# A change to a kernel

A Trainium2 kernel in raw Bass. Each change is traced through the code before it is run; then its result is given, and at the end why.

## The inputs

From the reference program:

~~~python
kernel_name = 'mk_adaln_attn_ffn_d1_seqx_r4_c9ca4f'
~~~

The reference program's inputs, by name, type and shape:

~~~text
x: float32 [4, 512, 512]
fside_BxSxS_0: float32 [4, 512, 512]
cond_512: float32 [4, 128]
L0_cond_w: float32 [512]
L0_cond_u: float32 [512]
L0_attn_ln1_g: float32 [512]
L0_attn_ln1_b: float32 [512]
L0_attn_ln2_g: float32 [512]
L0_attn_ln2_b: float32 [512]
L0_attn_tm_w: float32 [512]
L0_attn_tm_u: float32 [512]
L0_attn_tm_mu_r: float32 [512]
L0_attn_tm_mu_k: float32 [512]
L0_attn_tm_mu_v: float32 [512]
L0_attn_tm_Wr: float32 [512, 512]
L0_attn_tm_Wk: float32 [512, 512]
L0_attn_tm_Wv: float32 [512, 512]
L0_attn_tm_Wout: float32 [512, 512]
L0_attn_cm_mu_r: float32 [512]
L0_attn_cm_mu_k: float32 [512]
L0_attn_cm_Wr: float32 [512, 512]
L0_attn_cm_Wk: float32 [512, 512]
L0_attn_cm_Wv: float32 [512, 512]
L0_cond2_w: float32 [512]
L0_cond2_u: float32 [512]
L0_ffn_gate_w: float32 [32, 512]
L0_ffn_gate_bias: float32 [32]
L0_ffn_fc1_w: float32 [256, 512]
L0_ffn_fc2_w: float32 [512, 256]
L0_ffn_w1: float32 [32, 256, 256]
L0_ffn_w2: float32 [32, 256, 256]
L0_ffn_shared_up_w: float32 [1024, 512]
L0_ffn_shared_down_w: float32 [512, 1024]
~~~

## The kernel

This version passes the check below. Parts that the changes do not touch are left out, as marked.

~~~python
import math
from contextlib import ExitStack
import concourse.bass as bass
from concourse import mybir
F32 = mybir.dt.float32
ALU = mybir.AluOpType
ACT = mybir.ActivationFunctionType
AX = mybir.AxisListType
P = 128
VECTORS = ['cond_w', 'cond2_w', 'cond_u', 'cond2_u', 'tm_u', 'ln1_g', 'ln1_b', 'ln2_g', 'ln2_b',
           'mu_r', 'mu_k', 'mu_v', 'cm_mu_r', 'cm_mu_k']
SQUARES = ['Wr', 'Wk', 'Wv', 'Wout', 'cWr', 'cWk', 'cWv']
KEY_CAP = 30.0
DEN_FLOOR = 1e-8
LN_EPS = 1e-5
ROUTED_SCALE = 2.5
GATE_SHIFT = -math.log(1e-8)
class Steps:
    def __init__(self, eng, sem):
        self.eng, self.sem, self.base, self.n = eng, sem, 0, 0
    def did(self, instruction):
        instruction.then_inc(self.sem, 1)
        self.n += 1
    def wait(self):
        self.eng.wait_ge(self.sem, self.base + self.n)
    def rebase(self, base):
        self.base, self.n = base, 0
def build(nc, A):
    B, C, T = A['xT'].shape
    K = C // P
    E = A['gateT'].shape[1]
    LAT = A['fc1T'].shape[1]
    KL = LAT // P
    INTER = A['w1T'].shape[2]
    KI = INTER // P
    SH = A['upT'].shape[1]
    KS = SH // P
    TT = T // P
    NT = B * TT
    G = 4
    EG = E // G
    TOPG, TOPK = 2, 8
    SLOT_BLOCKS = -(-((B * T * TOPK + E * (P - 1)) // P) // 4) * 4
    assert T == 512 and C == 512 and B == 4 and K == 4
    ROW = LAT + 24
    AT_W, AT_POS, AT_TOKEN = LAT, LAT + TOPK, LAT + 2 * TOPK
    RING = 4
    slots_in = nc.dram_tensor("slots_in", [SLOT_BLOCKS, P, ROW], F32).ap()
    sums = [nc.dram_tensor(f"sums{r}", [B * T + P, LAT], F32).ap() for r in range(RING)]
    xs_dram = nc.dram_tensor("xs_scratch", [B, C, T], F32).ap()
    ctx = ExitStack()
    with ctx:
        limit = 212800 // 4
        arena = ctx.enter_context(nc.sbuf_tensor("arena", [P, limit], F32))
        psum = ctx.enter_context(nc.psum_tensor("banks", [P, 8, 512], F32))
# ... lines 56 to 67 left out
        def sem(name):
            return ctx.enter_context(nc.semaphore(name))
# ... lines 70 to 83 left out
        MIXES = ['mu_r', 'mu_k', 'mu_v', 'cm_mu_r', 'cm_mu_k']
        mix_columns = place(3, len(MIXES), K)
        MUG, RESTG, FIRSTB = (mix_columns[:, n] for n in range(3))
        XN = place(B, K, T)
        kept = top[0]
        W = {n: place(K, C) for n in SQUARES}
        H = place(K, T)
        MR, MK, MV = (place(K, T) for _ in range(3))
        NR, NK = (place(K, T) for _ in range(2))
        PROD = place(K, T)
        R2S = place(K, T)
        K2S = MK
        vec = R2S[:, 0, 0:len(VECTORS) * K].rearrange("p (v k) -> p v k", k=K)
        SIGS = place(2, T)
        SRt, SKt = SIGS[:, 0], SIGS[:, 1]
        XA = place(K, T)
        XF = place(K, T)
        RS, TMP = (place(T) for _ in range(2))
        decay, scratch32 = (TMP[:, n * 32:n * 32 + 2 * K * B].rearrange("p (w k b) -> p w k b", w=2, k=K) for n in range(2))
        def side(b, m):
            if isinstance(b, int) and b == B - 1:
                return XA[:, 2 + m] if m < 2 else SIGS[:, m - 2]
            if m < 2:
                return Q2[:, m]
            return XA[:, m - 2] if isinstance(b, int) and b == B - 2 else NK[:, m - 2]
        def side_made(b, m):
            if isinstance(b, int) and b >= B - 2:
                return 8 * (B - 1) + K * (b - B + 2) + m + 1
            return 8 * (b + 1) + ORDER.index((1, m)) + 1
        def direct(b):
            return isinstance(b, int) and b >= B - 2
        def xs_out(b, m):
            return XS[:, b, m] if direct(b) else side(b, m)
        at_keys = top[0]
        KV = place(2, T)
        EK, EV = (place(T) for _ in range(2))
        EU = place(2, T)
        EUV = place(T)
        F = place(2, 2, T)
        INV = place(T)
        Q2 = place(2, T)
        ZROW = place(ROW)
        ZEROS, ZEROED = 20, 2 * RING
        RKV = ((0, 1, 2), (3, 4, 7))
        O_BANK = (0, 1, 3, 4)
        def mix_banks(b):
            if isinstance(b, int) and b == B - 1:
                return dict(k2=(3, 4, 0, 1), r2=(7, 2, 3, 4), v2=(0, 1, 7, 2))
            return dict(k2=(0, 1, 3, 4), r2=(2, 7, 0, 1), v2=(3, 4, 2, 7))
        def V(name, k):
            return vec[:, VECTORS.index(name), k:k + 1]
        DECAY = psum[:, 6, 0:2 * K * B].rearrange("p (w k b) -> p w k b", w=2, k=K)
        STAT = psum[:, 5, :]
        def dcol_of(table, it):
            return table[:, it['w'], it['k'], bass.ds(it['b'], 1)]
        def column(table, name, k):
            return table[:, MIXES.index(name), k:k + 1]
        def mixed(which):
            return (MIXES[:3], (MR, MK, MV)) if which == 1 else (MIXES[:2:-1], (NK, NR))
        def squares(which, b):
            return MR if which == 1 and not (isinstance(b, int) and b == 1) else NR
        def bank(n):
            return psum[:, n, :]
        S = {n: sem(n) for n in '''
            params_loaded ones_ready cond_summed cond_ready rest_ready log_exp columns_ready
            keys_clipped keys_exp bonus_exp ev_ready euv_ready fwd_done bwd_done den_ready num_ready inv_ready scaled_by_inv fin_done
            gates_ready
            k_loaded0 k_loaded1
            first_x_loaded xa_loaded sigx_ready y_tile
            z1_ready sq1_ready mean1_done var1_done rs1_ready norm1_ready own1_ready mix1_ready
            z2_ready sq2_ready mean2_done var2_done rs2_ready norm2_ready own2_ready mix2_ready mix_columns shifts_ready
            r_mm k_mm v_mm o_mm r2_mm k2_mm v2_mm
            r_evac k_evac v_evac o_evac r2_evac k2_evac k2_ready v2_evac
            xf_loaded x_summed
            xnew_ready xnew_sig xs_ready xs_stored0 xs_stored1
            dve_step act_step sp_settled
            up_loaded down_loaded down_step fg_loaded bias_loaded fg_mm logits_copied rows_copied sig_ready
            selected ranked routed ident_ready slots_zeroed sums_zeroed zero_ready scattered
            weighed up_mm up_relu up_ready down_mm down_evac w1_loaded w2_loaded
            xg_loaded0 xg_loaded1 xg_loaded2 xg_loaded3 meta_ready
            t1_mm xT_copied m1_mm h_relu h_ready t2_mm hT_copied m2_mm y_copied
            combined yT_mm yT_ready fc2_loaded fc2_mm out_ready out_stored0
            '''.split()}
        w_loaded = {n: sem("loaded_" + n) for n in SQUARES}
        xs_in = [sem(f"xs_in{b}") for b in range(B - 2)]
        y_added = [sem(f"y_added{r}") for r in range(RING)]
        sums_loaded = [[sem(f"sums_loaded{b}_{r}") for r in range(RING)] for b in range(B)]
        def item(i, half, b, k, w, par):
            return dict(i=i, half=half, b=b, k=k, w=w, par=par, prev=None)
        first_items = [item(k, k // 2, 0, k, 0, k % 2) for k in range(K)]
        ORDER = [(1, 0)] + [(0, k) for k in range(K)] + [(1, k) for k in range(1, K)]
        def body_items(b):
            return [item(8 * b + j, 4 * b + j // 2, b - 1 if w else b + 1, k, w, j % 2)
                    for j, (w, k) in enumerate(ORDER)]
        second_items = [item(K + k, (K + k) // 2, 1, k, 0, k % 2) for k in range(K)]
        last_items = [item(8 * (B - 1) + j, 4 * (B - 1) + j // 2, B - 2 + j // K, j % K, 1, j % 2) for j in range(8)]
        def view(dram, b):
            return dram[b].rearrange("(k p) t -> p k t", p=P)
        NB = SLOT_BLOCKS
        NP = NB // 2
        top[0] = kept
        W1 = place(E, KL, INTER)
        top[0] = kept
        XS = place(B, K, T)
        UPW = place(K, SH)
        DOWNW = place(KS, C)
        assert top[0] == kept + E * KL * INTER
        region2 = top[0]
        W2 = place(E, KI, LAT)
        end2 = top[0]
        top[0] = region2
        place(8)
        FG = place(K, LAT + E)
        BIAS = place(E)
        SC = place(NT, E)
        assert top[0] <= region2 + K * T
        SB, SEL, EQ, PRE, RM, CW = (place(NT, E) for _ in range(6))
        M8 = place(NT * G, 8)
        GS, GM, OFF = (place(NT, G) for _ in range(3))
        RK, RE = (place(NT, G, G) for _ in range(2))
        LOWER = place(G, G)
        T8 = place(NT, 8)
        CNT, TOT = (place(NT) for _ in range(2))
        COL, INC = (place(E, NT) for _ in range(2))
        RM2 = place(E, NT)
        MANY = place(E, NT)
        NBK, ENDB, START = (place(E) for _ in range(3))
        EBL = place(NB, E)
        EQ3 = arena[:, top[0] - NB * E:top[0] - NB * E + NT * TOPK * E]\
            .rearrange("p (n j e) -> p n j e", n=NT, j=TOPK)
        EBF = place(NB)
        STRICT = place(P)
        JCOL = place(NT)
        ICOL = place(NB)
        assert top[0] <= end2, (top[0], end2)
        top[0] = kept
        YB = place(B, RING, TT, LAT)
        assert top[0] <= region2
        top[0] = region2
        YL = place(2, KL, T)
        YR = place(NT, LAT)
        assert top[0] <= end2
        top[0] = end2
        HS = place(KS, T)
# ... lines 228 to 230 left out
        XLR = place(NT, ROW)
        rings_end = top[0]
        IDENT = place(P)
        POS = place(NT, TOPK)
        POSU = POS.bitcast(mybir.dt.uint32)
        TOKEN = place(NT)
        SLOT = place(NB)
        EB = place(NB)
        EBU = EB.bitcast(mybir.dt.uint32)
        DEST = place(NB)
        DESTU = DEST.bitcast(mybir.dt.uint32)
        WS = place(NB)
        EQW = place(2, 2, TOPK)
        FC2 = place(KL, C)
        DOWNT = place(2, C)
        after = top[0]
        top[0] = end2
        XTB = place(2, 2, KL, P)
        HB = place(2, 2, INTER)
        HTB = place(2, 2, KI, P)
        assert top[0] <= hs_end
        YO = place(4, 2, LAT)
        assert top[0] >= hs_end
        XGB = place(4, 2, ROW)
        assert top[0] <= rings_end
        top[0] = after
        def ld(sp, dst, name):
            return sp.dma_start(dst, A[name].rearrange("(k p) d -> p k d", p=P))
        def pair(dram, i):
            return dram[bass.ds(2 * i, 2)].rearrange("c p d -> p c d")
        def xg_load(sp, i, q, h):
            if not (isinstance(i, int) and i < 4):
                sp.wait_ge(S['t1_mm'], i - 3)
                sp.wait_ge(S['meta_ready'], i - 3)
                sp.sem_inc(S['sp_settled'], 1)
            sp.dma_start(XGB[:, q], pair(slots_in, i)).then_inc(S[f'xg_loaded{q}'], 16)
        def stored(b):
            return 16 * (2 * b + 3)
        def front_done(eng):
            for q in range(2):
                eng.wait_ge(S[f'xs_stored{q}'], stored(B - 3))
            eng.wait_ge(S['xs_ready'], 4 * B)
        def part2_early_sp(sp, bs):
            if 0 in bs:
                sp.wait_ge(S['v_mm'], 4 * B)
                ld(sp, FG[:, :, 0:LAT], 'fc1T').then_inc(S['fg_loaded'], 16)
                ld(sp, FG[:, :, LAT:], 'gateT').then_inc(S['fg_loaded'], 16)
                sp.dma_start(BIAS, A['bias'].partition_broadcast(P)).then_inc(S['bias_loaded'], 16)
            for q in range(2):
                sp.wait_ge(S[f'xs_stored{q}'], stored(bs[-1]))
            for b in bs:
                sp.dma_start(XS[:, b], view(xs_dram, b)).then_inc(xs_in[b], 16)
        def part2_sp(sp):
            front_done(sp)
# ... lines 285 to 293 left out
            def load_w2(n):
                sp.dma_start(W2[:, n * quarter:(n + 1) * quarter], w2[:, n * quarter:(n + 1) * quarter])\
                  .then_inc(S['w2_loaded'], 16)
            def load_w1(e, n):
                sp.dma_start(W1[:, e:e + n], w1[:, e:e + n]).then_inc(S['w1_loaded'], 16)
# ... lines 299 to 320 left out
            def load_sums(b, r):
                sp.dma_start(YB[:, b, r], sums[r][b * T:(b + 1) * T].rearrange("(n p) d -> p n d", p=P))\
                  .then_inc(sums_loaded[b][r], 16)
# ... lines 324 to 331 left out
            for b in range(B):
                for m in range(K):
                    sp.wait_ge(S['out_ready'], 4 * b + m + 1)
                    sp.dma_start(view(A['out'], b)[:, m, :], XN[:, b, m]).then_inc(S['out_stored0'], 16)
            sp.wait_ge(S['out_stored0'], 16 * B * K)
        def reached(g):
            groups = NT * TOPK // 4
            order = [of for of, _ in stream()]
            first = len(order) // 6
            done = order[:first + (len(order) - first - 2) * g // groups]
            return done.count('up'), done.count('down')
        def part3_pool(pool):
            front_done(pool)
            pool.wait_ge(S['v2_mm'], 4 * B)
            pool.memset(IDENT, 0.0)
            pool.memset(STRICT, 1.0).then_inc(S['ident_ready'], 1)
            pool.wait_ge(S['ident_ready'], 1)
            pool.affine_select(out=IDENT, in_=IDENT, compare_op=ALU.not_equal, fill=1.0, base=0,
                               pattern=[[-1, P]], channel_multiplier=1)
            pool.affine_select(out=STRICT, in_=STRICT, compare_op=ALU.is_gt, fill=0.0, base=0,
                               pattern=[[1, P]], channel_multiplier=-1)
            pool.iota(JCOL, pattern=[[P, NT]], base=0, channel_multiplier=0, allow_small_or_imprecise_dtypes=True)
            pool.iota(TOKEN, pattern=[[P, NT]], base=0, channel_multiplier=1, allow_small_or_imprecise_dtypes=True)
            pool.iota(SLOT, pattern=[[P, NB]], base=1, channel_multiplier=1, allow_small_or_imprecise_dtypes=True)
            pool.iota(ICOL, pattern=[[1, NB]], base=0, channel_multiplier=0,
                      allow_small_or_imprecise_dtypes=True).then_inc(S['ident_ready'], 1)
            pool.wait_ge(S['routed'], 1)
            pool.wait_ge(S['rows_copied'], NT)
            pool.wait_ge(S['slots_zeroed'], 16 * ZEROS)
            rows_in = slots_in.rearrange("i p d -> (i p) d")
            for n in range(NT):
                if n % TT == 0:
                    pool.wait_ge(S['weighed'], n // TT + 1)
                for j in range(TOPK):
                    if j % 4 == 0:
                        ups, downs = reached((n * TOPK + j) // 4)
                        pool.wait_ge(S['up_mm'], ups)
                        if downs % KS:
                            pool.wait_ge(S['down_step'], (KS - 1) * (downs // KS) + downs % KS)
                        elif downs:
                            pool.wait_ge(S['down_mm'], K * (downs // KS))
                    pool.indirect_dma_start(rows_in, bass.IndirectOffsetOnAxis(ap=POSU[:, n, j:j + 1], axis=0),
                                            XLR[:, n], None).then_inc(S['scattered'], 16)
            pool.wait_ge(S['scattered'], 16 * TOPK * NT)
            pool.wait_ge(S['sums_zeroed'], 16 * ZEROED)
            for i in range(NP):
                pool.wait_ge(S['y_copied'], i + 1)
                pool.wait_ge(S['meta_ready'], i + 1)
                for c in range(2):
                    g = 2 * i + c
                    if g >= RING:
                        pool.wait_ge(y_added[g % RING], 16 * (g // RING))
                    pool.indirect_dma_start(sums[g % RING], bass.IndirectOffsetOnAxis(ap=DESTU[:, g:g + 1], axis=0),
                                            YO[:, i % 4, c], None, compute_op=ALU.add)\
                        .then_inc(y_added[g % RING], 16)
        DOWN_BANK = (2, 3, 4, 7)
        LAG = KS - 2
        def stream():
            for n in range(KS * B + LAG):
                if n < KS * B:
                    yield 'up', n
                if n >= LAG:
                    yield 'down', n - LAG
        EARLY = NT - TT
        AHEAD = EARLY - 3
        FG_BANK = [(3, 4, 0, 1, 7, 2)[n % 6] if n < AHEAD else (5, 6, 3, 4, 7, 2, 5)[n - AHEAD] for n in range(NT)]
# ... lines 398 to 418 left out
        def logits(act, tiles):
            for n in tiles:
                act.wait_ge(S['fg_mm'], n + 1)
                act.activation(SC[:, n], bank(FG_BANK[n])[:, LAT:LAT + E], ACT.Copy).then_inc(S['logits_copied'], 1)
        def rows(dve, tiles):
            for n in tiles:
                dve.wait_ge(S['logits_copied'], n + 1)
                dve.tensor_copy(XLR[:, n, 0:LAT], bank(FG_BANK[n])[:, 0:LAT]).then_inc(S['rows_copied'], 1)
        def part2_pe(pe):
            def product(out, w, x, m, kt):
                for k in range(kt):
                    ins = pe.matmul(out, w[:, k, m * P:(m + 1) * P], x[k], start=(k == 0), stop=(k == kt - 1))
                return ins
            def up(n):
                b, m = divmod(n, KS)
                if n == 0:
                    pe.wait_ge(S['up_loaded'], 16)
                if m == 0 and b < B - 2:
                    pe.wait_ge(xs_in[b], 16)
                if n >= 2:
                    pe.wait_ge(S['up_relu'], n - 1)
                product(bank(n % 2), UPW, [XS[:, b, k] for k in range(K)], m, K).then_inc(S['up_mm'], 1)
# ... lines 441 to 455 left out
            def ranks():
                pe.wait_ge(S['selected'], 1)
                pe.wait_ge(S['ident_ready'], 2)
                pe.matmul(bank(5), STRICT, SEL.rearrange("p n e -> p (n e)"), start=True, stop=True)
                pe.matmul(bank(6), ones, SEL.rearrange("p n e -> p (n e)"), start=True, stop=True)\
                  .then_inc(S['ranked'], 1)
# ... lines 462 to 470 left out
            def experts(i):
                return [nc.values_load(EBU[0:1, bass.ds(2 * i + c, 1)], engines=(mybir.EngineType.PE,), min_val=0,
                                       max_val=E - 1, skip_runtime_bounds_check_because="the routing caps it")
                        for c in range(2)]
# ... lines 475 to 483 left out
            def m1(i, q, h, e):
                pe.wait_ge(S['xT_copied'], i + 1)
                if not (isinstance(i, int) and i < 2):
                    pe.wait_ge(S['h_relu'], i - 1)
                for c in range(2):
                    for k in range(KL):
                        ins = pe.matmul(bank(2 + q % 2)[:, c * INTER:(c + 1) * INTER], XTB[:, q % 2, c, k],
                                        W1[:, bass.ds(e[c], 1), k].rearrange("p o i -> p (o i)"),
                                        start=(k == 0), stop=(k == KL - 1))
                ins.then_inc(S['m1_mm'], 1)
# ... lines 494 to 502 left out
            def m2(i, q, h, e):
                pe.wait_ge(S['hT_copied'], i + 1)
                if not (isinstance(i, int) and i < 2):
                    pe.wait_ge(S['y_copied'], i - 1)
                for c in range(2):
                    for k in range(KI):
                        ins = pe.matmul(bank(6 + q % 2)[:, c * LAT:(c + 1) * LAT], HTB[:, q % 2, c, k],
                                        W2[:, bass.ds(e[c], 1), k].rearrange("p o i -> p (o i)"),
                                        start=(k == 0), stop=(k == KI - 1))
                ins.then_inc(S['m2_mm'], 1)
# ... lines 513 to 515 left out
                    def at(f, d, *more):
                        f(4 * h + q + d, (q + d) % 4, h + (q + d) // 4, *more)
# ... lines 518 to 585 left out
            def relu(i, q, h):
                act.wait_ge(S['m1_mm'], i + 1)
                if not (isinstance(i, int) and i < 2):
                    act.wait_ge(S['t2_mm'], i - 1)
                act.activation(HB[:, q % 2].rearrange("p c i -> p (c i)"), bank(2 + q % 2), ACT.Relu)\
                   .then_inc(S['h_relu'], 1)
            def hT(i, q, h):
                act.wait_ge(S['t2_mm'], i + 1)
                if not (isinstance(i, int) and i < 2):
                    act.wait_ge(S['m2_mm'], i - 1)
                act.activation(HTB[:, q % 2].rearrange("p c k s -> p (c k s)"), bank(4 + q % 2), ACT.Copy)\
                   .then_inc(S['hT_copied'], 1)
            def result(i, q, h):
                act.wait_ge(S['m2_mm'], i + 1)
                if not (isinstance(i, int) and i < 4):
                    for c in range(2):
                        act.wait_ge(y_added[(2 * q + c) % RING], 32 * h + 16 * (q // 2) - 16)
                act.activation(YO[:, q].rearrange("p c d -> p (c d)"), bank(6 + q % 2), ACT.Copy)\
                   .then_inc(S['y_copied'], 1)
            def four(h, first, last):
                for q in range(4):
                    if not (last and q > 2):
                        relu(4 * h + q + 1, (q + 1) % 4, h + (q + 1) // 4)
                    hT(4 * h + q, q, h)
                    if not (first and q == 0):
                        result(4 * h + q - 1, (q + 3) % 4, h - (q == 0))
# ... lines 612 to 624 left out
        def part2_dve(dve, step):
            def did(ins):
                step.did(ins)
                step.wait()
# ... lines 629 to 694 left out
            PLACES = XLR[:, :, AT_POS:AT_POS + TOPK]
# ... lines 696 to 704 left out
            def weigh(g):
                of = slice(TT * g, TT * (g + 1))
                slot_rows = SB[:, of].rearrange("p n (o e) -> p n o e", o=1).to_broadcast([P, TT, TOPK, E])
                eight = PLACES[:, of].rearrange("p n (j o) -> p n j o", o=1).to_broadcast([P, TT, TOPK, E])
                shares = CW[:, of].rearrange("p n (o e) -> p n o e", o=1).to_broadcast([P, TT, TOPK, E])
                did(dve.tensor_tensor(EQ3[:, of], slot_rows, eight, ALU.is_equal))
                did(dve.tensor_tensor(EQ3[:, of], EQ3[:, of], shares, ALU.mult))
                dve.tensor_reduce(XLR[:, of, AT_W:AT_W + TOPK], EQ3[:, of], AX.X, ALU.add).then_inc(S['weighed'], 1)
# ... lines 713 to 722 left out
            down(dve, 3)
            def xT(i, q, h):
                dve.wait_ge(S['t1_mm'], i + 1)
                if not (isinstance(i, int) and i < 2):
                    dve.wait_ge(S['m1_mm'], i - 1)
                dve.tensor_copy(XTB[:, q % 2].rearrange("p c k s -> p (c k s)"), bank(q % 2)).then_inc(S['xT_copied'], 1)
            def meta(i, q):
                mine = bass.ds(2 * i, 2)
                places = SLOT[:, mine].rearrange("p (c o) -> p c o", o=1).to_broadcast([P, 2, TOPK])
                step.did(dve.tensor_tensor(EQW[:, q % 2], XGB[:, q, :, AT_POS:AT_POS + TOPK], places, ALU.is_equal))
# ... lines 733 to 737 left out
            def hidden(i, q, h):
                dve.wait_ge(S['h_relu'], i + 1)
                dve.wait_ge(S['meta_ready'], i + 1)
                for c in range(2):
                    ins = dve.scalar_tensor_tensor(HB[:, q % 2, c], HB[:, q % 2, c], WS[:, bass.ds(2 * i + c, 1)],
                                                   HB[:, q % 2, c], ALU.mult, ALU.mult)
                ins.then_inc(S['h_ready'], 1)
            def four(h, last):
                for q in range(4):
                    if not (last and q > 1):
                        xT(4 * h + q + 2, (q + 2) % 4, h + (q + 2) // 4)
                        meta(4 * h + q + 2, (q + 2) % 4)
                    if not (last and q > 2):
                        hidden(4 * h + q + 1, (q + 1) % 4, h + (q + 1) // 4)
            xT(0, 0, 0)
            meta(0, 0)
            xT(1, 1, 0)
            meta(1, 1)
            hidden(0, 0, 0)
            four(0, False)
            at, one = step.base + step.n, 2 * 4
            with dve.Fori(1, NP // 4 - 1) as h:
                step.rebase(at + one * (h - 1))
                four(h, False)
                assert step.n == one, step.n
            step.rebase(at + one * (NP // 4 - 2))
            four(NP // 4 - 1, True)
            def combine(b):
                whole = YR[:, b * TT:(b + 1) * TT]
                for r in range(2):
                    dve.wait_ge(sums_loaded[b][r], 16)
                step.did(dve.tensor_tensor(whole, YB[:, b, 0], YB[:, b, 1], ALU.add))
                dve.wait_ge(sums_loaded[b][2], 16)
                step.wait()
                step.did(dve.tensor_tensor(whole, whole, YB[:, b, 2], ALU.add))
                dve.wait_ge(sums_loaded[b][3], 16)
                step.wait()
                dve.tensor_tensor(whole, whole, YB[:, b, 3], ALU.add).then_inc(S['combined'], 1)
            def out(b):
                for m in range(K):
                    dve.wait_ge(S['fc2_mm'], 4 * b + m + 1)
                    dve.tensor_tensor(XN[:, b, m], XN[:, b, m], bank((7, 0, 1, 2)[m]), ALU.add).then_inc(S['out_ready'], 1)
            combine(0)
            combine(1)
            out(0)
            combine(2)
            out(1)
            combine(3)
            out(2)
            out(3)
        def down_tile(dve, b, m):
            n = K * b + m
            dve.wait_ge(S['down_mm'], n + 1)
            dve.tensor_tensor(XN[:, b, m], XN[:, b, m], bank(DOWN_BANK[m]), ALU.add).then_inc(S['down_evac'], 1)
        def down(dve, b):
            for m in range(K):
                down_tile(dve, b, m)
        block = ctx.enter_context(nc.Block())
        @block.sync
        def _(sp):
            for q in range(2):
                sp.sem_inc(S[f'xs_stored{q}'], 16)
            sp.dma_start(vec, A['vectors'].rearrange("p (v k) -> p v k", k=K)).then_inc(S['params_loaded'], 16)
            sp.dma_start(condT, A['condT']).then_inc(S['params_loaded'], 16)
            def settle():
                sp.sem_inc(S['sp_settled'], 1)
            def load_key(it):
                par = it['par']
                if not (isinstance(it['i'], int) and it['i'] < 2):
                    sp.wait_ge(S['euv_ready'], it['i'] - 1)
                settle()
                sp.dma_start(KV[:, par], view(A['fT'], it['b'])[:, it['k'], :]).then_inc(S[f'k_loaded{par}'], 16)
            def load_x(b):
                if not (isinstance(b, int) and b == 1):
                    sp.wait_ge(S['y_tile'], 4 * b)
                settle()
                sp.dma_start(XA, view(A['xT'], b)).then_inc(S['xa_loaded'], 16)
            def load_x_again(b):
                sp.dma_start(XF, view(A['xT'], b)).then_inc(S['xf_loaded'], 16)
            def store_xs(b, m):
                sp.wait_ge(S['xs_ready'], 4 * b + m + 1)
                settle()
                sp.dma_start(view(xs_dram, b)[:, m, :], side(b, m)).then_inc(S[f'xs_stored{m % 2}'], 16)
            def final(b):
                for m in range(K):
                    store_xs(b, m)
            def zero_slots(z):
                per = SLOT_BLOCKS // ZEROS
                sp.dma_start(slots_in[bass.ds(z * per, per)].rearrange("i p d -> p i d"),
                             ZROW.rearrange("p (o d) -> p o d", o=1).to_broadcast([P, per, ROW]))\
                  .then_inc(S['slots_zeroed'], 16)
            def zero_sums(r, half):
                tiles = (slice(0, NT // 2), slice(NT // 2, NT + 1))[half]
                sp.dma_start(sums[r].rearrange("(i p) d -> p i d", p=P)[:, tiles],
                             ZROW[:, 0:LAT].rearrange("p (o d) -> p o d", o=1).to_broadcast([P, tiles.stop - tiles.start, LAT]))\
                  .then_inc(S['sums_zeroed'], 16)
            def load_square(n):
                sp.dma_start(W[n], A[n].rearrange("(k p) d -> p k d", p=P)).then_inc(w_loaded[n], 16)
            def iteration(b, prev, nxt, items, following):
                for n, it in enumerate(items):
                    nx = items[n + 1] if n + 1 < len(items) else following
                    if nx is not None:
                        load_key(nx)
                    if prev and n == 0:
                        load_x_again(b - 1)
                    if not prev and n < 3:
                        load_square(SQUARES[4 + n])
                    if not prev and n == 0:
                        sp.wait_ge(S['zero_ready'], 2)
                    if nxt:
                        zero_slots(8 * b + n - 4 if prev else n)
                    else:
                        zero_sums(n // 2, n % 2)
                    if nxt and n == 1:
                        load_x(b + 1)
                if not nxt:
                    sp.wait_ge(S['x_summed'], K * (B - 1))
                    load_x_again(b)
                    part2_early_sp(sp, range(B - 2))
                if prev and nxt:
                    final(b - 1)
            for it in first_items[:2]:
                load_key(it)
            sp.dma_start(XF, view(A['xT'], 0)).then_inc(S['first_x_loaded'], 16)
            load_square('Wr')
            load_key(first_items[2])
            load_square('Wk')
            load_key(first_items[3])
            load_square('Wv')
            load_key(second_items[0])
            load_square('Wout')
            iteration(0, False, True, second_items, body_items(1)[0])
            with sp.Fori(1, B - 1) as b:
                iteration(b, True, True, body_items(b), body_items(b + 1)[0])
            iteration(B - 1, True, False, last_items, None)
            sp.wait_ge(S['r2_mm'], 4 * B)
            ld(sp, UPW, 'upT').then_inc(S['up_loaded'], 16)
            part2_sp(sp)
        @block.gpsimd
        def _(pool):
            def mid(it):
                i, par = it['i'], it['par']
                pool.wait_ge(S['keys_exp'], i + 1)
                pool.tensor_tensor(EV, EK, KV[:, par], ALU.mult).then_inc(S['ev_ready'], 1)
            def post(it):
                i, par = it['i'], it['par']
                pool.wait_ge(S['euv_ready'], i + 1)
                pool.tensor_tensor(F[:, par, 0], F[:, par, 0], EUV, ALU.add).then_inc(S['num_ready'], 1)
                pool.wait_ge(S['inv_ready'], i + 1)
                pool.tensor_tensor(F[:, par, 1], F[:, par, 1], INV, ALU.mult)
                pool.wait_ge(S['num_ready'], i + 1)
                pool.tensor_tensor(F[:, par, 0], F[:, par, 0], INV, ALU.mult).then_inc(S['scaled_by_inv'], 1)
            def gate_product(b, m):
                pool.wait_ge(S['k_evac'], 4 * b + m + 1)
                if m == 0 and not (isinstance(b, int) and b == 0):
                    pool.wait_ge(S['o_mm'], 4 * b)
                pool.tensor_tensor(PROD[:, m], SRt, SKt, ALU.mult).then_inc(S['gates_ready'], 1)
            FIRST, USUAL = {2: (0,), 3: (1,), 4: (2, 3)}, {0: (1,), 1: (2, 3)}
            def slots(items, following, b=None, gates={}, adds=False):
                for n, it in enumerate(items):
                    nx = items[n + 1] if n + 1 < len(items) else following
                    if adds and 3 <= n < 3 + K:
                        add_x(b - 1, n - 3)
                    early = gates is USUAL and n == 1
                    if not early:
                        for m in gates.get(n, ()):
                            gate_product(b, m)
                    if adds and n == 7 and following is not None:
                        gate_product(b + 1, 0)
                    late = not adds and n == 3 and gates is FIRST
                    if nx is not None and not late:
                        mid(nx)
                    if early:
                        for m in gates.get(n, ()):
                            gate_product(b, m)
                    post(it)
                    if late:
                        mid(nx)
                for m in gates.get(len(items), ()):
                    gate_product(b, m)
            def add_x(b, m):
                if m == 0:
                    pool.wait_ge(S['z2_ready'], b + 1)
                    pool.wait_ge(S['xf_loaded'], 16 * (b + 1))
                whole = XN[:, bass.ds(b, 1), m].rearrange("p o t -> p (o t)")
                pool.tensor_tensor(whole, whole, XF[:, m], ALU.add).then_inc(S['x_summed'], 1)
            pool.wait_ge(S['zero_ready'], 1)
            pool.iota(ZROW[:, AT_TOKEN:AT_TOKEN + 1], pattern=[[0, 1]], base=B * T, channel_multiplier=1,
                      allow_small_or_imprecise_dtypes=True).then_inc(S['zero_ready'], 1)
            mid(first_items[0])
            slots(first_items, second_items[0])
            slots(second_items, body_items(1)[0], 0, FIRST)
            gate_product(1, 0)
            with pool.Fori(1, B - 1) as b:
                slots(body_items(b), body_items(b + 1)[0], b, USUAL, True)
            slots(last_items, None, B - 1, USUAL, True)
            for m in range(K):
                add_x(B - 1, m)
            part3_pool(pool)
        @block.scalar
        def _(act):
            step = Steps(act, S['act_step'])
            act.wait_ge(S['params_loaded'], 32)
            ww = vec[:, 0:2, :].rearrange("p w k -> p (w k)")
            step.did(act.activation(wexp, ww, ACT.Exp))
            step.wait()
            step.did(act.activation(wexp, wexp, ACT.Exp, scale=-1.0))
            act.wait_ge(S['cond_summed'], 1)
            act.activation(tf, bank(7)[:, 0:B], ACT.Sigmoid).then_inc(S['cond_ready'], 1)
            def pre(it):
                i, par = it['i'], it['par']
                act.wait_ge(S['keys_clipped'], i + 1)
                act.activation(EK, EK, ACT.Exp).then_inc(S['keys_exp'], 1)
                act.activation(EU[:, par], KV[:, par], ACT.Exp, bias=dcol_of(bonus_b, it)).then_inc(S['bonus_exp'], 1)
            def post(it):
                i, par = it['i'], it['par']
                act.wait_ge(S['den_ready'], i + 1)
                act.wait_ge(S['scaled_by_inv'], i)
                step.did(act.activation(INV, F[:, par, 1], ACT.Ln, scale=dcol_of(rest, it)))
                step.wait()
                act.activation(INV, INV, ACT.Exp, scale=-1.0, bias=dcol_of(log_rest, it)).then_inc(S['inv_ready'], 1)
            def slot(it, nx):
                if nx is not None:
                    pre(nx)
                post(it)
            def gates(b, m):
                act.wait_ge(S['gates_ready'], 4 * b + m)
                act.wait_ge(S['r_mm'], 4 * b + m + 1)
                act.activation(SRt, bank(RKV[m % 2][0]), ACT.Sigmoid).then_inc(S['r_evac'], 1)
                act.wait_ge(S['k_mm'], 4 * b + m + 1)
                act.activation(SKt, bank(RKV[m % 2][1]), ACT.Sigmoid, bias=tmu[:, m:m + 1]).then_inc(S['k_evac'], 1)
            def square(which, b):
                act.wait_ge(S[f'z{which}_ready'], b + 1)
                dst = squares(which, b)
                act.activation(dst, H, ACT.Square).then_inc(S[f'sq{which}_ready'], 1)
            def rsqrt(which, b):
                act.wait_ge(S[f'var{which}_done'], b + 1)
                if which == 2 and isinstance(b, int):
                    act.wait_ge(S['xs_ready'], 4 * min(b, B - 2))
                step.did(act.activation(RS, STAT, ACT.Ln, bias=eps_col))
                step.wait()
                act.activation(RS, RS, ACT.Exp, scale=-0.5).then_inc(S[f'rs{which}_ready'], 1)
            act.wait_ge(S['mix_columns'], len(MIXES))
            act.wait_ge(S['shifts_ready'], 1)
            def own(which, b, only=None):
                for n, (name, out) in enumerate(zip(*mixed(which))):
                    if only is not None and n != only:
                        continue
                    if name == 'mu_k' and not (isinstance(b, int) and b < 2):
                        act.wait_ge(S['v2_mm'], 4 * (b - 1))
                    if name == 'mu_v' and isinstance(b, int) and b == 1:
                        act.wait_ge(S['v_mm'], 4)
                    if name == 'cm_mu_k' and not (isinstance(b, int) and b == 0):
                        for q in range(2):
                            act.wait_ge(S[f'xs_stored{q}'], stored(b - 1 if not isinstance(b, int) else min(b - 1, B - 3)))
                    for k in range(K):
                        if n == 0 and k % 2 == 0:
                            act.wait_ge(S[f'norm{which}_ready'], 2 * b + k // 2 + 1)
                        act.activation(out[:, k], H[:, k], ACT.Identity, scale=column(MUG, name, k),
                                       bias=shift_b[:, which - 1, k:k + 1]).then_inc(S[f'own{which}_ready'], 1)
            def sig_first_x():
                act.wait_ge(S['first_x_loaded'], 16)
                for k in range(K):
                    ins = act.activation(XF[:, k], XF[:, k], ACT.Sigmoid)
                    ins.then_inc(S['sigx_ready'], 1)
            def sig_x(b):
                act.wait_ge(S['xa_loaded'], 16 * b)
                for k in range(K):
                    act.activation(XA[:, k], XA[:, k], ACT.Sigmoid).then_inc(S['sigx_ready'], 1)
            def receptance2(b, m):
                act.wait_ge(S['r2_mm'], 4 * b + m + 1)
                act.activation(R2S[:, m], bank(mix_banks(b)['r2'][m]), ACT.Sigmoid).then_inc(S['r2_evac'], 1)
            def key2(b, m):
                act.wait_ge(S['k2_mm'], 4 * b + m + 1)
                act.activation(K2S[:, m], bank(mix_banks(b)['k2'][m]), ACT.Relu).then_inc(S['k2_evac'], 1)
                if m % 2:
                    act.wait_ge(S['k2_evac'], 4 * b + m + 1)
                    act.activation(K2S[:, m - 1:m + 1], K2S[:, m - 1:m + 1], ACT.Square).then_inc(S['k2_ready'], 1)
            def sig_new(b):
                for m in range(K):
                    act.wait_ge(S['xnew_ready'], 4 * b + m + 1)
                    if m >= 2 and not direct(b):
                        act.wait_ge(S['xs_ready'], 4 * b + m - 1)
                    act.activation(xs_out(b, m) if direct(b) else (TMP, RS)[m % 2], XN[:, bass.ds(b, 1), m].rearrange("p o t -> p (o t)"), ACT.Sigmoid).then_inc(S['xnew_sig'], 1)
            def front(b):
                square(1, b)
                rsqrt(1, b)
                own(1, b)
            def ln_exp():
                act.preload_act_table_set("natural_log_exp_and_others")
# ... lines 1028 to 1119 left out
        def _(dve):
# ... lines 1121 to 1168 left out
            def xn(b, m):
                return XN[:, bass.ds(b, 1), m].rearrange("p o t -> p (o t)")
            def xn_all(b):
                return XN[:, bass.ds(b, 1)].rearrange("p o k t -> p (o k) t")
            def clip(it):
                par = it['par']
                dve.wait_ge(S[f'k_loaded{par}'], 16 * it['half'] + 16)
                step.wait()
                dve.tensor_scalar(EK, KV[:, par], KEY_CAP, None, ALU.min).then_inc(S['keys_clipped'], 1)
# ... lines 1178 to 1189 left out
            def back(it, n):
                par = it['par']
                d = dcol_of(DECAY, it).to_broadcast([P, T])
                return dve.tensor_tensor_scan(F[:, par, n, ::-1], d, F[:, par, n, ::-1],
                                              ini[:, par, n:n + 1], ALU.mult, ALU.add)
# ... lines 1195 to 1203 left out
            def bonus_num(it):
                i, par = it['i'], it['par']
                if not (isinstance(i, int) and i < 1):
                    dve.wait_ge(S['num_ready'], i)
                dve.scalar_tensor_tensor(EUV, EU[:, par], dcol_of(caps, it), KV[:, par], ALU.min, ALU.mult)\
                   .then_inc(S['euv_ready'], 1)
# ... lines 1210 to 1217 left out
                if it['w'] and last:
                    if it['b'] == B - 2 and k < 2:
                        dve.wait_ge(S[f'xs_stored{k % 2}'], stored(B - 3))
                    if it['b'] == B - 1 and k == 2:
                        dve.wait_ge(S['gates_ready'], 4 * B)
                dst = side(it['b'], k) if it['w'] else xn(it['b'], k)
                dve.scalar_tensor_tensor(dst, F[:, par, 1], 2.0, F[:, par, 0], ALU.subtract, ALU.mult)\
                   .then_inc(S['fin_done'], 1)
            def slot(it, between=lambda: None):
                fwd(it)
                dve.wait_ge(S['fwd_done'], it['i'] + 1)
                back(it, 1).then_inc(S['bwd_done'], 1)
                if it['next'] is not None:
                    clip(it['next'])
                if it['prev'] is not None:
                    fin(it['prev'])
                between()
                back(it, 0)
                bonus_den(it)
                bonus_num(it)
            def product(b, m):
                dve.wait_ge(S['gates_ready'], 4 * b + m + 1)
                dve.wait_ge(S['v_mm'], 4 * b + m + 1)
                dve.tensor_tensor(PROD[:, m], PROD[:, m], bank(RKV[m % 2][2]), ALU.mult).then_inc(S['v_evac'], 1)
            def y_stage(b, ks=range(K)):
                for k in ks:
                    dve.wait_ge(S['sigx_ready'], 4 * b + k + 1)
                    if k == 0:
                        dve.wait_ge(S['fin_done'], K * (b + 1) if isinstance(b, int) and b < 2 else 8 * b - 3)
                    sig = XF[:, k] if isinstance(b, int) and b == 0 else XA[:, k]
                    ins = dve.scalar_tensor_tensor(xn(b, k), sig, out_scale[:, bass.ds(b, 1)], xn(b, k),
                                                   ALU.mult, ALU.mult)
                    ins.then_inc(S['y_tile'], 1)
            def residual(b, m):
                dve.wait_ge(S['o_mm'], 4 * b + m + 1)
                dve.tensor_tensor(xn(b, m), xn(b, m), bank(O_BANK[m]), ALU.add).then_inc(S['o_evac'], 1)
            def center(which, b):
                dve.wait_ge(S[f'mean{which}_done'], b + 1)
                mean = psum[:, 5:6, :].to_broadcast([P, K, T])
                dve.tensor_tensor(H, xn_all(b), mean, ALU.subtract).then_inc(S[f'z{which}_ready'], 1)
            def normalise(which, b):
                dve.wait_ge(S[f'rs{which}_ready'], b + 1)
                step.did(dve.scalar_tensor_tensor(TMP, STAT, eps_col, RS, ALU.add, ALU.mult))
                step.wait()
                step.did(dve.tensor_tensor(TMP, TMP, RS, ALU.mult))
                step.wait()
                step.did(dve.scalar_tensor_tensor(RS, TMP, 3.0, RS, ALU.subtract, ALU.mult))
                step.wait()
                half = K // 2
                rs = RS.rearrange("p (o t) -> p o t", o=1).to_broadcast([P, half, T])
                for k in range(0, K, half):
                    dve.tensor_tensor(H[:, k:k + half], H[:, k:k + half], rs, ALU.mult)\
                       .then_inc(S[f'norm{which}_ready'], 1)
            def mixes(which, b, between=lambda n: None):
                names, outs = mixed(which)
                for n, (name, out) in enumerate(zip(names, outs)):
                    for k in range(K):
                        dve.wait_ge(S[f'own{which}_ready'], K * len(names) * b + K * n + k + 1)
                        ins = dve.scalar_tensor_tensor(out[:, k, 1:T], H[:, k, 0:T - 1], column(RESTG, name, k),
                                                       out[:, k, 1:T], ALU.mult, ALU.add)
                    first = FIRSTB[:, MIXES.index(name)].rearrange("p (k o) -> p k o", o=1)
                    ins = dve.tensor_tensor(out[:, :, 0:1], out[:, :, 0:1], first, ALU.add)
                    ins.then_inc(S[f'mix{which}_ready'], 1)
                    between(n)
            def final_a(b, m):
                dve.wait_ge(S['v2_mm'], 4 * b + m + 1)
                dve.wait_ge(S['r2_evac'], 4 * b + m + 1)
                dve.tensor_tensor(R2S[:, m], R2S[:, m], bank(mix_banks(b)['v2'][m]), ALU.mult).then_inc(S['v2_evac'], 1)
            def x_new(b, m):
                dve.wait_ge(S['x_summed'], 4 * b + m + 1)
                dve.wait_ge(S['v2_evac'], 4 * b + m + 1)
                dve.tensor_tensor(xn(b, m), xn(b, m), R2S[:, m], ALU.add).then_inc(S['xnew_ready'], 1)
            def x_side(b, m):
                dve.wait_ge(S['xnew_sig'], 4 * b + m + 1)
                dve.wait_ge(S['fin_done'], side_made(b, m))
                dve.scalar_tensor_tensor(xs_out(b, m), xs_out(b, m) if direct(b) else (TMP, RS)[m % 2], out_scale[:, bass.ds(b, 1)], side(b, m),
                                         ALU.mult, ALU.mult).then_inc(S['xs_ready'], 1)
            def x_new_all(b):
                for m in range(K):
                    x_new(b, m)
            def x_sides(b, ms=range(K)):
                for m in ms:
                    x_side(b, m)
            def chain(items, following):
                for n, it in enumerate(items):
                    it['prev'] = items[n - 1] if n else None
                    it['next'] = items[n + 1] if n + 1 < len(items) else following
                return items
            def iteration(b, nxt):
                items = chain(body_items(b) if nxt else last_items, body_items(b + 1)[0] if nxt else None)
                def open_second():
                    product(b, 0)
                    normalise(2, b - 1)
                def mix_second():
                    product(b, 1)
                    mixes(2, b - 1)
                slot(items[0], open_second)
                slot(items[1], mix_second)
                product(b, 2)
                product(b, 3)
                slot(items[2])
                slot(items[3])
                slot(items[4])
                if nxt:
                    slot(items[5], lambda: y_stage(b + 1))
                    center(1, b + 1)
                else:
                    slot(items[5])
                slot(items[6])
                for m in range(K):
                    final_a(b - 1, m)
                if nxt:
                    normalise(1, b + 1)
                    mixes(1, b + 1, between=lambda n: residuals(b, n))
                slot(items[7])
                if nxt:
                    dve.wait_ge(S['mix1_ready'], 3 * b + 6)
                else:
                    for n in range(2):
                        residuals(b, n)
                center(2, b)
                fin(items[7])
                x_new_all(b - 1)
                x_sides(b - 1)
            def residuals(b, n):
                if n < 2:
                    residual(b, 2 * n)
                    residual(b, 2 * n + 1)
            chain(first_items, second_items[0])
            items = chain(second_items, body_items(1)[0])
            items[0]['prev'] = first_items[-1]
            clip(first_items[0])
            for it in first_items:
                slot(it)
            slot(items[0], lambda: y_stage(0))
            center(1, 0)
            slot(items[1])
            normalise(1, 0)
            mixes(1, 0)
# ... lines 1357 to 1385 left out
        def _(pe):
            def product(out, w, x, m, kt, done):
                for k in range(kt):
                    ins = pe.matmul(out, w[:, k, m * P:(m + 1) * P], x[:, k], start=(k == 0), stop=(k == kt - 1))
                ins.then_inc(done, 1)
# ... lines 1391 to 1394 left out
            def xn(b):
                return XN[:, bass.ds(b, 1)].rearrange("p o k t -> p (o k) t")
            def mean(which, b):
                src = xn(b)
# ... lines 1399 to 1405 left out
            def var(which, b):
                src = squares(which, b)
                pe.wait_ge(S[f'sq{which}_ready'], b + 1)
                for k in range(K):
                    ins = pe.matmul(STAT, ones, src[:, k], start=(k == 0), stop=(k == K - 1))
                ins.then_inc(S[f'var{which}_done'], 1)
# ... lines 1412 to 1450 left out
            def r2(b):
                pe.wait_ge(S['mix2_ready'], 2 * b + 2)
                for m in range(K):
                    if m >= 2:
                        pe.wait_ge(S['k2_evac'], 4 * b + m - 1)
                    elif not (isinstance(b, int) and b == B - 1):
                        pe.wait_ge(S['v_evac'], 4 * b + 7 + m)
                    product(bank(mix_banks(b)['r2'][m]), W['cWr'], NR, m, K, S['r2_mm'])
            def v2(b, m):
                if m == 0:
                    pe.wait_ge(S['k2_ready'], 2 * b + 2)
                if m >= 2:
                    pe.wait_ge(S['r2_evac'], 4 * b + m - 1)
                product(bank(mix_banks(b)['v2'][m]), W['cWv'], K2S, m, K, S['v2_mm'])
# ... lines 1465 to 1499 left out
def kernel(**inputs):
# ... lines 1501 to 1508 left out
    arrays = {
        'xT': f['x'].transpose(0, 2, 1), 'fT': f['fside_BxSxS_0'].transpose(0, 2, 1), 'condT': f['cond_512'].T,
        'vectors': np.concatenate([cols(n) for n in names], axis=1),
        'Wr': f['L0_attn_tm_Wr'].T, 'Wk': f['L0_attn_tm_Wk'].T, 'Wv': f['L0_attn_tm_Wv'].T,
# ... lines 1513 to 1520 left out
    aps = {n: nc.dram_tensor(n, a.shape, F32, kind="ExternalInput").ap() for n, a in arrays.items()}
    b, t, c = f['x'].shape
    aps['out'] = nc.dram_tensor("out", (b, c, t), F32, kind="ExternalOutput").ap()
# ... lines 1524 to 1527 left out
~~~

## The check

Each version is built for the chip and then run in the instruction-level simulator with its race detector on. The run must end, and the outputs must be finite and agree with the reference within bounds. A version can fail by a data race, a semaphore race, a deadlock, NaN or inf, wrong values, a read of memory that it has not written, or a refusal by the build. The simulator fills memory that was never written with NaN and refuses most reads of bytes that still belong to an earlier tile. The race detector takes semaphore waits and drains, with what follows from them, as order. Queue order serves between TensorE's matmuls and transposes, except in the row-tile case below; on another engine it does not order a compute instruction's write after an earlier compute instruction's read, whatever the distance. It also counts as data races, when nothing orders them, two engines on one PSUM bank and 32-partition quadrant, reads included; two matmuls from different row tiles of one tiling mode into one bank and quadrant; and two Pool instructions in which different Q7 cores both read or both write the same 16 partitions, the cores being counted from each operand's start partition. A wait on an engine's compute instruction covers its earlier compute instructions. Most reads of SBUF or PSUM bytes last written under another tensor's name are refused, padding included.

## Change 1, to the kernel above

~~~diff
--- before.py
+++ after.py
@@ -154,7 +154,7 @@
             z2_ready sq2_ready mean2_done var2_done rs2_ready norm2_ready own2_ready mix2_ready mix_columns shifts_ready
             r_mm k_mm v_mm o_mm r2_mm k2_mm v2_mm
             r_evac k_evac v_evac o_evac r2_evac k2_evac k2_ready v2_evac
-            xf_loaded x_summed
+            x_summed
             xnew_ready xnew_sig xs_ready xs_stored0 xs_stored1
             dve_step act_step sp_settled
             up_loaded down_loaded down_step fg_loaded bias_loaded fg_mm logits_copied rows_copied sig_ready
@@ -812,8 +812,6 @@
                     sp.wait_ge(S['y_tile'], 4 * b)
                 settle()
                 sp.dma_start(XA, view(A['xT'], b)).then_inc(S['xa_loaded'], 16)
-            def load_x_again(b):
-                sp.dma_start(XF, view(A['xT'], b)).then_inc(S['xf_loaded'], 16)
             def store_xs(b, m):
                 sp.wait_ge(S['xs_ready'], 4 * b + m + 1)
                 settle()
@@ -838,8 +836,6 @@
                     nx = items[n + 1] if n + 1 < len(items) else following
                     if nx is not None:
                         load_key(nx)
-                    if prev and n == 0:
-                        load_x_again(b - 1)
                     if not prev and n < 3:
                         load_square(SQUARES[4 + n])
                     if not prev and n == 0:
@@ -851,8 +847,6 @@
                     if nxt and n == 1:
                         load_x(b + 1)
                 if not nxt:
-                    sp.wait_ge(S['x_summed'], K * (B - 1))
-                    load_x_again(b)
                     part2_early_sp(sp, range(B - 2))
                 if prev and nxt:
                     final(b - 1)
@@ -896,8 +890,8 @@
             def slots(items, following, b=None, gates={}, adds=False):
                 for n, it in enumerate(items):
                     nx = items[n + 1] if n + 1 < len(items) else following
-                    if adds and 3 <= n < 3 + K:
-                        add_x(b - 1, n - 3)
+                    if adds and n == 0:
+                        add_x(b - 1)
                     early = gates is USUAL and n == 1
                     if not early:
                         for m in gates.get(n, ()):
@@ -915,12 +909,10 @@
                         mid(nx)
                 for m in gates.get(len(items), ()):
                     gate_product(b, m)
-            def add_x(b, m):
-                if m == 0:
-                    pool.wait_ge(S['z2_ready'], b + 1)
-                    pool.wait_ge(S['xf_loaded'], 16 * (b + 1))
-                whole = XN[:, bass.ds(b, 1), m].rearrange("p o t -> p (o t)")
-                pool.tensor_tensor(whole, whole, XF[:, m], ALU.add).then_inc(S['x_summed'], 1)
+            def add_x(b):
+                pool.wait_ge(S['z2_ready'], b + 1)
+                whole = XN[:, bass.ds(b, 1)].rearrange("p o k t -> p (o k) t")
+                pool.dma_start(whole, view(A['xT'], b), accum_op=ALU.add).then_inc(S['x_summed'], 16)
             pool.wait_ge(S['zero_ready'], 1)
             pool.iota(ZROW[:, AT_TOKEN:AT_TOKEN + 1], pattern=[[0, 1]], base=B * T, channel_multiplier=1,
                       allow_small_or_imprecise_dtypes=True).then_inc(S['zero_ready'], 1)
@@ -931,8 +923,7 @@
             with pool.Fori(1, B - 1) as b:
                 slots(body_items(b), body_items(b + 1)[0], b, USUAL, True)
             slots(last_items, None, B - 1, USUAL, True)
-            for m in range(K):
-                add_x(B - 1, m)
+            add_x(B - 1)
             part3_pool(pool)
         @block.scalar
         def _(act):
@@ -1284,7 +1275,7 @@
                 dve.wait_ge(S['r2_evac'], 4 * b + m + 1)
                 dve.tensor_tensor(R2S[:, m], R2S[:, m], bank(mix_banks(b)['v2'][m]), ALU.mult).then_inc(S['v2_evac'], 1)
             def x_new(b, m):
-                dve.wait_ge(S['x_summed'], 4 * b + m + 1)
+                dve.wait_ge(S['x_summed'], 16 * (b + 1))
                 dve.wait_ge(S['v2_evac'], 4 * b + m + 1)
                 dve.tensor_tensor(xn(b, m), xn(b, m), R2S[:, m], ALU.add).then_inc(S['xnew_ready'], 1)
             def x_side(b, m):
~~~

### Trace

1. The diff, hunk by hunk.
 - The semaphore list drops `xf_loaded` and keeps `x_summed`.
 - SP loses `load_x_again`, which loaded XF and raised `xf_loaded`.
 - SP's `iteration` loses the call at `prev and n == 0`. It also loses `sp.wait_ge(S['x_summed'], K * (B - 1))` and the last reload.
 - Pool's `slots` calls `add_x(b - 1)` once at n == 0, instead of four calls at n = 3..6.
 - Pool's `add_x` becomes a single `pool.dma_start(whole, view(A['xT'], b), accum_op=ALU.add)` into XN[b], with `x_summed` += 16. Only the `z2_ready` wait stays.
 - The Pool tail makes one call, `add_x(B - 1)`.
 - DVE's `x_new` waits for `x_summed` at 16 * (b + 1) instead of 4 * b + m + 1.

2. Legality of the new operand. The destination is SBUF, shape [128, 4, 512] F32, and the source is the DRAM view "p k t", also F32 with a contiguous last dim of 512. The Trainium skill's DMA page ties accumulation during DMA to SWDGE, issued from GpSimd, and Pool is the issuer. Dim 0 is the partition on both sides, so later dims do not step partitions. Each row run is 2 KiB, giving 128 * 4 = 512 data runs. No destination element is named twice. No cast and no PSUM are involved, so the form is sound.

3. Does the accumulate start before XN[b] is settled? `center(2, b)` reads XN[b] and raises `z2_ready`. It waits for `mean2_done`, after PE has read XN[b], and it follows the four `residual(b, m)` calls on DVE. A wait on that increment covers the earlier DVE instructions. The start of each accumulate is therefore ordered after the writes and reads of its own XN[b].

4. Does the removed SP work leave XF unread or unsafe? The first load stays, under `first_x_loaded`. `sig_first_x` and `y_stage(0)` read those bytes. Later batches use XA. The only reader of the reloaded XF was the old `add_x`, which is gone, so no stale read of XF appears in the printed lines. The removed `x_summed` wait guarded XF against that reader and has no such job left. FG's exact address cannot be formed, because `place` is left out. Its load still waits for `v_mm` at 4 * B = 16.

5. Counts. Four accumulates run, for batches 0..3: batch 0 in the Fori trip b = 1, batch 1 in trip b = 2, batch 2 in `last_items`, and batch 3 in the tail. `x_summed` ends at 64. `x_new(0)` waits for 16, `x_new(1)` for 32, `x_new(2)` for 48 and `x_new(3)` for 64. The totals agree, and no wait asks for more than will arrive. Whether an unseen line also uses `x_summed` is not shown.

6. Deadlock from moving `add_x(b - 1)` to n == 0? In trip b = 1 Pool waits there for `z2_ready` 1, which comes from `center(2, 0)`. That sits in the left-out DVE prologue, before `iteration(1)` does `normalise(2, 0)`. In trip 2 it waits for 2, raised by `center(2, 1)` in DVE's trip 1. DVE reaches it after `slot(items[7])`, without Pool work of trip 2. In the last trip it waits for 3, from `center(2, 2)` in trip 2. The tail waits for 4, from `center(2, 3)` in the last DVE iteration, just before `fin(items[7])`. Pool has already done its share of the last item by then. No cycle shows.

7. Does each `x_summed` wait name one DMA only? Previously `x_summed` was raised by Pool instructions; now it is raised by DMAs, and the question is whether two can be in flight together. At trip 2 Pool issues `add_x(1)` after `z2_ready` reaches 2. DVE's order in trip 1 ends with `center(2, b)`, `fin(items[7])`, `x_new_all(b - 1)`, `x_sides(b - 1)`. `z2_ready` = 2 is thus raised before DVE executes its wait for `x_summed` >= 16. That increment does not show that DMA 0 has landed.

8. Could another path hold `add_x(1)` back until DMA 0 has landed? Only `x_new` waits for `x_summed` in the printed code, and Pool itself never does. A path through DVE's `x_new(0, ...)` would have to reach Pool before its trip 2. Pool's last works in trip 1 are `gate_product(2, 0)`, `mid(nx)` and `post(items[7])`.
 - `mid(nx)` needs a clip, which DVE does inside `slot(items[7])`, before `center`.
 - `post(items[7])` needs `euv_ready` and `inv_ready` for item 7, also fed from that slot. It produces the scaled F that `fin(items[7])` consumes, and that `fin` precedes `x_new_all(0)`.
 - `gate_product(2, 0)` stands before that `post` on Pool. Its `k_evac` therefore cannot depend on `sig_new(0)` of `x_new`'s result without a cycle.
 
 The waits inside `fin` are partly left out, but they must cover F's scaling for the passing version to be right. No path closes the gap.

9. Does issuing both on the Pool queue order them? The DMA page of the Trainium skill says two DMAs through the same engine are not ordered. It also says two DMAs in flight sharing one semaphore can let a wait pass before the earlier one has landed. After `z2_ready` 2, DMA 0 and DMA 1 may both be outstanding. The wait for 16 on DVE can then be met by increments of DMA 1, or by a mix. The same holds for 32 with DMAs 1 and 2, because `add_x(2)` follows only `center(2, 2)` while `x_new_all(1)` comes later. It holds again for 48 with DMA 3, issued after `center(2, 3)` and ahead of `x_new_all(2)`. The neighbouring code keeps one semaphore per slot, as in `y_added[g % RING]` with its wait before reuse.

10. Consequence for data. If the wait is met wrongly, `x_new` reads and writes XN[0] while the accumulate still holds an old value to write back, so an addition can be lost. This overlap stems from the ambiguous wait. On likely timing DMA 0 has about one iteration to finish, so values would probably be right. The fault is one of missing order, not of a certain bad number.

11. Weighing. Legality, totals, progress and the start of each accumulate all close. What stays open is `x_summed`: unordered increments from successive accumulate DMAs against DVE's waits at 16, 32 and 48. A detector that works from order should report it as a semaphore race, first around the wait for 16. The unordered XN access is the same fault's second face and ranks below it. The forecast is a semaphore race.

Verdict before the run: it fails with a semaphore race (chance of passing: 10 in 100).

### Result

The version failed with a semaphore race.

~~~text
SemaphoreRace: DVE (I-4230) waits for semaphore $159 x_summed >= 16, which can be met by Pool (I-565) (incremented it to 16) and also by Pool (I-565) (incremented it to 32): on hardware the wait may pass after either.
~~~

## Trying a fix

Steps 7 to 9 already found this fault. DVE (I-4230) is `x_new`'s wait for `x_summed` >= 16. Pool (I-565) is the looped accumulate, whose increments to 16 and 32 are unordered. `add_x` must wait for all earlier accumulates, which covers 16, 32 and 48 despite the runtime `b`.

~~~diff
--- before.py
+++ after.py
@@ -911,4 +911,5 @@
                     gate_product(b, m)
             def add_x(b):
+                pool.wait_ge(S['x_summed'], 16 * b)
                 pool.wait_ge(S['z2_ready'], b + 1)
                 whole = XN[:, bass.ds(b, 1)].rearrange("p o k t -> p (o k) t")
~~~

Accumulate b now starts only after `x_summed` has reached 16 * b, so its increments follow those that the earlier DVE wait counted. The totals stay 16, 32, 48 and 64. The new wait depends only on DMAs already issued and is 0 for batch 0, so it adds no cycle. What remains is a left-out user of `x_summed`, or a data race that the first report hid, around the removed SP wait or XN. Both seem unlikely. Chance of passing: 84 in 100.

The patched version passed the check.

The run confirms that Pool's wait for 16 * b removes the reported race and that no second fault shows; the patched version was not run on a chip. It does not test 32 and 48 apart. The patch cures the fault, because each accumulate is issued after the earlier ones have landed. It gives up any overlap between successive accumulates, and Pool's later work in the slot waits too. The accumulating DMA is kept.

## Why change 1 failed

The rule is the check's: a later increment must not be able to meet a wait meant for an earlier one. It is safe if it is ordered after that wait, or after the increments that the wait counted. The Trainium skill's DMA page gives the hardware reason, as step 9 reports. Before the change Pool `tensor_tensor` instructions raised `x_summed` by 1 each, on one engine in program order, so a count named the additions it covered.

A chip could be harmed too (not run): DVE could update XN[0] while the accumulate is between its read and its write. The same page says that a DMA's write landing in that interval is lost; that an engine's write would be lost likewise is an inference.

The trace in hindsight. The forecast was right. Step 7 decided it, by placing `z2_ready` = 2 ahead of DVE's wait for 16. Step 8 tested the remaining Pool work of trip 1 and found no path back from `x_new`, and step 9 joined this to the shared semaphore. The message confirms the first wait; the overlaps at 32 and 48 follow from the code but are not named. Steps 3, 6 and 8 lean partly on left-out lines (`mean`, the DVE prologue, `fin`), and the timing remark in step 10 is a guess. The pass settles the doubts about legality, counts and progress in the simulator. The unordered XN access of step 10 is absent from the patched version, because Pool's waits at 16, 32 and 48 make the waits on the DVE unambiguous.

To carry over. When compute instructions that count on a semaphore are replaced by DMAs, check that each later DMA's increments are ordered after the consumer's wait for the earlier count, or after the increments that this wait counts. A wait by the issuer for the earlier DMAs' full count is one way, and a semaphore for each DMA in flight is another. A start condition raised before the consumer's wait, and not itself ordered after the earlier DMA's increments, gives no such order.
